# Selective state-space scan mixer followed by a routed expert feed-forward layer

A Trainium2 kernel in raw Bass, and a series of changes to it. Each change is traced through the code, then its result is given.

The kernel handles 4 batches of 256 tokens: each batch is projected, convolved, turned into step sizes, scanned over 16 states in 16 steps, gated and added to the residual. Each of 8 token tiles then passes through 10 feed-forward units, two shared and eight routed. `schedule` gives every task between a fixed prologue and the closing `flush` a time, and `one_at_a_time` builds a single `order` in which `psM` (bank `M`) and `psD`/`psB` (bank `D`) have one holder at a time. The four compute engines walk that same list, and each issues its own part of each task. Semaphore counts order the engines against each other, and rings such as `hT` with 4 slots are reused after a counted wait.

## The inputs

The reference program's inputs, by name, type and shape:

~~~text
x: float32 [4, 256, 256]
ctx_1024: float32 [4, 256, 128]
g_xattn: float32 [1]
g_ffn: float32 [1]
L0_xattn_in_proj_w: float32 [256, 128]
L0_xattn_conv_w: float32 [256, 4]
L0_xattn_conv_b: float32 [256]
L0_xattn_x_proj_w: float32 [40, 256]
L0_xattn_dt_proj_w: float32 [256, 8]
L0_xattn_dt_proj_b: float32 [256]
L0_xattn_A_log: float32 [256, 16]
L0_xattn_D: float32 [256]
L0_ffn_gate_w: float32 [8, 256]
L0_ffn_shared_wg: float32 [352, 256]
L0_ffn_shared_wu: float32 [352, 256]
L0_ffn_shared_wd: float32 [256, 352]
L0_ffn_exp_wg: float32 [8, 176, 256]
L0_ffn_exp_wu: float32 [8, 176, 256]
L0_ffn_exp_wd: float32 [8, 256, 176]
~~~

## The kernel

This version passes the check below. Parts that the changes do not touch are left out, as marked.

~~~python
from contextlib import ExitStack
import numpy as np
import concourse.bass as bass
from concourse import mybir
F32 = mybir.dt.float32
BF16 = mybir.dt.bfloat16
F32R = mybir.dt.float32r
U32 = mybir.dt.uint32
ALU = mybir.AluOpType
ACT = mybir.ActivationFunctionType
P = 128
B, L, D = 4, 256, 256
DM, DI, DS, DC, DR = 128, 256, 16, 4, 8
EH = DI // P
LH = L // P
KT = D // P
NE, FF = 8, 176
NU = NE + 2
FCAT = NU * FF
FB = (FCAT + P - 1) // P
LASTF = FCAT - (FB - 1) * P
SCALE = 2.5
EPS = 1e-5
PC_CONVW = 0
PC_CONVB = PC_CONVW + EH * DC
PC_DTB = PC_CONVB + EH
PC_D = PC_DTB + EH
PC_ALOG = PC_D + EH
PC_GX = PC_ALOG + EH * DS
PC_GF = PC_GX + 1
NPC = PC_GF + 1
XROWS = 3 * 2 * DS
XM = XROWS + DR
WARM = (6, 20, 1, 6)
PE_STATES = 8
DA_RING, DBU_RING, PROD_RING, HT_RING = 2, 3, 3, 4
STEPS = B * DS
NS = LH
HALF = DS // NS
W = NS * EH * P
TILES = B * LH
UNITS = B * LH * NU
NSPLIT = NU // 2
GROUPS = [(0, 4), (4, 8), (8, 12), (12, FB)]
NG = len(GROUPS)
def group_last_unit(g):
    return (min(GROUPS[g][1] * P, FCAT) - 1) // FF
def part_end(p):
    return (p + 1) * HALF
def step_range(m):
    b, n = divmod(m, DS)
    half, k = divmod(n, HALF)
    return b, NS * k, half * P, (half + 1) * P
AT = {"spread_c": 0.669, "keep_ends": 0.9, "scan": 0.39, "prod": 1.713}
BEFORE = {"project": 4.2, "project_out": 4.7, "tap0": 4.95, "tap1": 5.25, "tap2": 5.55, "tanh_u": 5.8,
          "silu_u": 6.1, "xproj": 7.802, "xproj_out": 8.529, "split0": 8.98, "split1": 9.2, "split2": 9.4, "dt": 9.6, "dt_out": 10.243, "soft_exp": 10.6,
          "log_1": 11.02, "soft_log": 11.2, "log_2": 11.6, "delta0": 12.485, "delta1": 13.151, "delta2": 13.574}
SHIFT = (0, 0.019, -0.078, -0.07)
BEHIND = {"skip": -0.408, "y_sum": 1.5, "gate_y": 1.726, "to_tokens": 2.226, "residual": 2.843, "stats": 3.129, "variance": 3.347,
          "norm": 3.7, "to_features": 4.27, "to_features_out": 4.937, "features_hi": 4.947, "features_lo": 4.989,
          "logits": 4.994, "logits_out": 5.188, "route": 5.4}
CHAIN_FROM = 1.3
CHAIN = (1.003, 1.144, 0.937, 1.145, 0.93, 1.152, 1.157, 1.225)
GATE = {"z_stats": 1.097, "z_norm": 4.198, "z_gate": 5.1}
WEIGHTS_FROM, WEIGHTS_EVERY = 4, 1.5
UNIT = {"up": 0, "gate": 0.026, "mul": 0.302, "hidden": 0.321}
SHARED_FROM, ROUTED_FROM = 5, -0.3
UNITS_PER_STEP = (1.149, 1.248, 1.248, 1.252, 1.248, 1.234, 1.199, 0.916)
def unit_times():
    at = []
    for unit in range(UNITS):
        t, j = divmod(unit, NU)
        time = part_end(t) + CHAIN_FROM + (SHARED_FROM - CHAIN_FROM if j < 2 else ROUTED_FROM - CHAIN_FROM) * CHAIN[t]
        if at:
            time = max(time, at[-1] + 1 / UNITS_PER_STEP[t])
        at.append(time)
    return at
def groups_after(unit, lag):
    u0 = unit - lag
    if u0 < 0 or u0 >= UNITS:
        return []
    t, j = divmod(u0, NU)
    return [NG * t + g for g in range(NG) if group_last_unit(g) == j]
DOWN_TIME = 1.9
HOLDS = {"project": ("M", "silu_u"), "xproj": ("M", "split2"), "dt": ("M", "log_2"), "y_sum": ("D", "gate_y"),
         "to_tokens": ("D", "residual"), "to_features": ("D", "to_features_out"), "logits": ("D", "route"),
         "down": ("D", "finish")}
def one_at_a_time(times):
    order, held = [], {"M": None, "D": ("gate_y", 0)}
    streams = ({task: "before" for task in BEFORE} | {task: "behind" for task in BEHIND}
               | {task: "units" for task in UNIT} | {"down": "down", "finish": "down"})
    waiting = {stream: [] for stream in ("before", "behind", "units", "down")}
    def holds(task, i):
        if task == "up":
            return ("M", "hidden") if groups_after(i, 2) else None
        return None if (task, i) == ("y_sum", 0) else HOLDS.get(task)
    def place(task, i):
        order.append((task, i))
        for bank in held:
            if held[bank] == (task, i):
                held[bank] = None
        if holds(task, i):
            bank, until = holds(task, i)
            held[bank] = (until, i)
    def may(task, i):
        if task == "down" and ("hidden", NU * i + NU + 1) not in order:
            return False
        return not holds(task, i) or held[holds(task, i)[0]] is None
    for time, task, i in times:
        if task in streams:
            waiting[streams[task]].append((task, i))
        else:
            place(task, i)
        moved = True
        while moved:
            moved = False
            for queue in waiting.values():
                while queue and may(*queue[0]):
                    place(*queue.pop(0))
                    moved = True
    assert not any(waiting.values())
    return order
def schedule():
    times = [(m + AT[task], task, m) for m in range(STEPS) for task in ("spread_c", "scan", "prod")]
    times += [(m + AT["keep_ends"], "keep_ends", m) for m in range(STEPS) if m % DS < HALF]
    times += [(DS * (b - 1) + at + SHIFT[b], task, b) for b in range(1, B) for task, at in BEFORE.items()]
    times += [(DS * b + at, task, b) for b in range(B) for task, at in GATE.items()]
    times += [(part_end(p) + CHAIN_FROM + (at - CHAIN_FROM) * CHAIN[p], task, p) for p in range(TILES)
# ... lines 129 to 131 left out
    at = unit_times()
    for unit in range(UNITS):
        times += [(at[unit] + UNIT[task], task, unit) for task in ("up", "hidden")]
        after = at[min(unit + 1, UNITS - 1)] + (unit + 1 == UNITS)
        times += [(after + UNIT[task], task, unit) for task in ("gate", "mul")]
    for t in range(TILES - 1):
        ready = at[min(NU * t + NU + 2, UNITS - 1)]
        times += [(ready - 0.001, "down", t), (ready + DOWN_TIME, "finish", t)]
    prologue = [(task, 0) for task in (
        "load", "project", "project_out", "tap0", "tap1", "tap2", "tanh_u", "silu_u", "xproj", "xproj_out", "split0",
        "dt", "split1", "split2", "dt_out", "soft_exp", "log_1", "soft_log", "log_2")]
    prologue += [("spread_b", 0), ("spread_b", 1)]
    prologue += [(task, 0) for task in ("delta0", "delta1", "delta2", "first")]
    return prologue + one_at_a_time(sorted(times)) + [("flush", UNITS), ("finish", TILES - 1)]
def mixer(nc, ctxT, x, params, w_in, w_x, w_dt, w_gate, w_up, w_down, ident_in, sel_in, out):
    order = schedule()
    with ExitStack() as stack:
        def sb(name, shape, dt=F32):
            return stack.enter_context(nc.sbuf_tensor(name, shape, dt))
        def ps(name, shape, dt=F32):
            return stack.enter_context(nc.psum_tensor(name, shape, dt))
        def sem(name):
            return stack.enter_context(nc.semaphore(name))
# ... lines 155 to 160 left out
        wg = sb("wg", [P, KT, NE])
        wup = sb("wup", [P, NU - NSPLIT, KT, 2 * FF])
        whi = sb("whi", [P, NSPLIT, KT, 2 * FF], F32R)
        wlo = sb("wlo", [P, NSPLIT, KT, 2 * FF], F32R)
# ... lines 165 to 167 left out
        zeros = sb("zeros", [P, 512], BF16)
        cwh = sb("cwh", [P, EH * DC + EH])
        aneg = sb("aneg", [P, EH * DS])
        aexp = sb("aexp", [P, EH * DS])
# ... lines 172 to 177 left out
        zrs = sb("zrs", [P, B * LH])
        zn = sb("zn", [P, LH, L])
        zt = sb("zt", [P, LH, L])
        sz = sb("sz", [P, LH, L])
        xh = sb("xh", [P, EH, L])
        u = sb("u", [P, 2, EH, L])
        xdbl = sb("xdbl", [P, L])
        parts = sb("parts", [XROWS, 2, L], BF16)
        dln = sb("dln", [P, EH, L])
        drel = sb("drel", [P, EH, L])
        dy = sb("dy", [P, EH, L])
        dnc = sb("dnc", [P, EH, L])
        dsum = dnc
        delta = sb("delta", [P, 2, EH, L])
        du = sb("du", [P, 2, EH, L])
        uD = sb("uD", [P, EH, P])
        bb = sb("bb", [P, 2, DS, L])
        dbu = sb("dbu", [P, DBU_RING, W])
        hs = sb("hs", [P, 2, W])
        prod = sb("prod", [P, PROD_RING, W])
        acc = sb("acc", [P, 2, W])
        ends = sb("ends", [P, HALF, NS * EH])
        yg = sb("yg", [P, EH, L])
        x2 = x_sb
        st2 = sb("st2", [P, LH, 6])
# ... lines 203 to 223 left out
        brows = nc.dram_tensor("brows", (B, DS, L), F32).ap()
# ... lines 225 to 261 left out
        def tile(ap):
            return ap.rearrange("p (s h l) -> p s h l", s=NS, h=EH)
        def soft(b):
            return psM[:, :] if b else psC[:, 1, :]
        def on_pe(m):
            return m < part_end(0)
        def added(m):
            if on_pe(m):
                return s_nsum, m + 1
            part, k = divmod(m - HALF, HALF)
            return s_add, (HALF - 1) * part + max(k, 1)
        def ends_of(m):
            return HALF * (m // DS) + m % HALF + 1
        def finish_delta(engine, task, i):
            if task == "delta0":
                engine.wait_ge(s_dnc, i + 1)
                engine.wait_ge(s_relu, i + 1)
                engine.tensor_tensor(dsum[:, :, :], drel[:, :, :], dnc[:, :, :], ALU.subtract).then_inc(s_del, 1)
            elif task == "delta1":
                engine.wait_ge(s_del, i + 1)
                engine.wait_ge(s_ln, i + 1)
                if i >= 2:
                    engine.wait_ge(s_dA, DS * (i - 1))
                    engine.wait_ge(s_dbu, DS * (i - 1))
                engine.tensor_tensor(delta[:, i % 2], dln[:, :, :], dsum[:, :, :], ALU.add).then_inc(s_delta, 1)
            else:
                engine.wait_ge(s_delta, i + 1)
                engine.wait_ge(s_u, i + 1)
                engine.tensor_tensor(du[:, i % 2], delta[:, i % 2], u[:, i % 2], ALU.mult).then_inc(s_du, 1)
        block = stack.enter_context(nc.Block())
# ... lines 292 to 331 left out
        def _(pe):
            psM_read, psD_read = [], []
            def take_misc(reader, value):
                if psM_read:
                    pe.wait_ge(*psM_read.pop())
                psM_read.append((reader, value))
            def take_sum(reader, value):
                if psD_read:
                    pe.wait_ge(*psD_read.pop())
                psD_read.append((reader, value))
            def down(g):
                t, q = divmod(g, NG)
                if g == 0:
# ... lines 345 to 348 left out
                for f in range(*GROUPS[q]):
                    m = P if f < FB - 1 else LASTF
                    c = (f - GROUPS[q][0]) * P
                    last = pe.matmul(psD[:, :], hT[0:m, g % HT_RING, c:c + P], wdn[0:m, f, :],
                                     start=(f == 0), stop=(f == FB - 1))
                last.then_inc(s_dn, 1)
            def spread_b(k):
                pe.wait_ge(s_parts, 1)
                for i in range(4):
                    last = pe.matmul(psU[:, k, i * P:(i + 1) * P], sel[0:XROWS, 4 * k + i, :], parts[:, 0, 0:P],
                                     start=True, stop=True)
                last.then_inc(s_bps, 1)
            def keep_warm(n):
                for _ in range(n):
                    pe.matmul(psC[:, 0, :], zeros[:, 0:P], zeros[:, :], start=True, stop=True)
            pe.wait_ge(s_blank, 1)
            keep_warm(WARM[0])
            for task, i in order:
                if i == 0 and task in ("xproj", "dt", "spread_b"):
                    keep_warm(WARM[("project", "xproj", "dt", "spread_b").index(task)])
                if task == "project":
                    take_misc(s_u, i + 1)
                    if i == 0:
                        pe.wait_ge(d_ctx0, 16)
                        pe.wait_ge(d_win, 16)
                    if i == 1:
                        pe.wait_ge(d_ctx, 16)
                    for h in range(EH):
                        last = pe.matmul(psM[:, h * L:(h + 1) * L], win[:, h * P:(h + 1) * P], ctx_sb[:, i, :],
                                         start=True, stop=True)
                    last.then_inc(s_xin, 1)
                elif task == "xproj":
                    take_misc(s_parts, i + 1)
                    if i == 0:
                        pe.wait_ge(d_wx, 16)
                    pe.wait_ge(s_u, i + 1)
                    for h in range(EH):
                        last = pe.matmul(psM[0:XM, 0:L], wx[:, h, :], u[:, i % 2, h, :], start=(h == 0), stop=(h == EH - 1))
                    last.then_inc(s_xdbl, 1)
                elif task == "dt":
                    if i == 0:
                        pe.wait_ge(d_wdt, 16)
                    else:
                        take_misc(s_dnc, i + 1)
                    pe.wait_ge(s_xd, i + 1)
                    for h in range(EH):
# ... lines 395 to 424 left out
                elif task == "y_sum":
                    half = i % LH
                    if i == 0:
                        pe.wait_ge(s_uD, 1)
                        pe.matmul(psD[:, :], ident[:, :], uD[:, :, :].rearrange("p h l -> p (h l)"),
                                  start=False, stop=True).then_inc(s_ys, 1)
                    else:
                        take_sum(s_yg, i + 1)
                        pe.wait_ge(s_uD, i + 1)
                        pe.matmul(psD[:, :], ident[:, :], uD[:, :, :].rearrange("p h l -> p (h l)"),
                                  start=True, stop=False)
                        pe.wait_ge(*added(part_end(i) - 1))
                        for j in range(NS):
                            last = pe.matmul(psD[:, :], ident[:, :], acc[:, i % 2, j * EH * P:(j + 1) * EH * P],
                                             start=False, stop=(j == NS - 1))
                        last.then_inc(s_ys, 1)
                elif task == "to_tokens":
# ... lines 442 to 455 left out
                    last.then_inc(s_hT2, 1)
                elif task == "logits":
                    take_sum(s_w, i + 1)
                    if i == 0:
                        pe.wait_ge(d_wg, 16)
                    pe.wait_ge(s_hnT, i + 1)
                    b, lh = divmod(i, LH)
                    for k in range(KT):
                        last = pe.matmul(psB[:, 0, 0:NE], hnT[:, b % 2, k, lh * P:(lh + 1) * P],
                                         wg[:, k, :], start=(k == 0), stop=(k == KT - 1))
                    last.then_inc(s_log, 1)
                if task in ("up", "flush"):
                    for unit in ([i] if task == "up" else range(UNITS, UNITS + 4)):
                        for g in groups_after(unit, 2):
                            t, q = divmod(g, NG)
                            take_misc(s_ht, g + 1)
                            pe.wait_ge(s_mul, unit - 1)
                            for f in range(*GROUPS[q]):
                                m = P if f < FB - 1 else LASTF
                                c = (f - GROUPS[q][0]) * P
                                last = pe.transpose(psM[0:m, c:c + P], hcat[:, t % 2, f * P:f * P + m], ident[:, :])
                            last.then_inc(s_tr, 1)
                        if unit < UNITS:
                            t, j = divmod(unit, NU)
                            b, lh = divmod(t, LH)
                            if unit == 0:
                                pe.wait_ge(d_wup, 16 * KT)
                            if j == 0:
                                pe.wait_ge(s_hnT, t + 1)
                            if unit >= 2:
                                pe.wait_ge(s_mul, unit - 1)
                            else:
                                pe.wait_ge(s_bb, unit + 1)
                            dst = psU[:, unit % 2, 0:2 * FF]
                            if j % 2 == 0:
                                for k in range(KT):
                                    last = pe.matmul(dst, hnT[:, b % 2, k, lh * P:(lh + 1) * P], wup[:, j // 2, k, :],
                                                     start=(k == 0), stop=(k == KT - 1))
                            else:
                                if unit == 1:
                                    pe.wait_ge(s_wlo, NSPLIT)
                                if j == 1:
                                    pe.wait_ge(s_hnlo, t + 1)
                                for k in range(KT):
                                    h_hi, h_lo = hnhi[:, t % 2, k, :], hnlo[:, t % 2, k, :]
                                    w_hi, w_lo = whi[:, j // 2, k, :], wlo[:, j // 2, k, :]
                                    pe.matmul(dst, h_hi, w_hi, start=(k == 0), stop=False)
                                    pe.matmul(dst, h_hi, w_lo, start=False, stop=False)
                                    last = pe.matmul(dst, h_lo, w_hi, start=False, stop=(k == KT - 1))
# ... lines 505 to 512 left out
        def _(act):
            act.dma_start(win[:, :], w_in).then_inc(d_win, 16)
            act.dma_start(par[:, :], params).then_inc(d_par, 16)
            def exps(m):
# ... lines 517 to 525 left out
                dst = tile(psA[:, m % DA_RING])
                if m % DS in (0, 1) and m >= DS:
                    act.copy(dst[:, :, :, 0], tile(zeros[:, 0:NS * EH])[:, :, :, 0])
                c = 1 if l0 == 0 else 0
                for j in range(NS):
                    for h in range(EH):
# ... lines 532 to 534 left out
            def copy_b(k):
                act.wait_ge(s_bps, k + 1)
                act.copy(bb[:, 0, 4 * k:4 * k + 4, 0:P], psU[:, k].rearrange("p (s l) -> p s l", l=P)).then_inc(s_bb, 1)
            for task, i in order:
                if task == "load":
                    act.preload_act_table_set("exp_and_others")
                    act.wait_ge(d_par, 16)
                    act.activation(gtanh[:, :], par[:, PC_GX:PC_GX + 2], ACT.Tanh).then_inc(s_gt, 1)
                    act.activation(aexp[:, :], par[:, PC_ALOG:PC_ALOG + EH * DS], ACT.Exp).then_inc(s_aexp, 1)
                elif task == "project_out":
                    act.wait_ge(s_xin, i + 1)
                    if i == 0:
                        act.wait_ge(s_half, 1)
                    else:
                        act.wait_ge(s_u, i)
                    for h in range(EH):
                        act.activation(xh[:, h, :], psM[:, h * L:(h + 1) * L], ACT.Identity,
                                       scale=Wh[:, h, DC - 1:DC],
                                       bias=cwh[:, EH * DC + h:EH * DC + h + 1]).then_inc(s_xh, 1)
                elif task == "tanh_u":
                    act.wait_ge(s_tap, EH * (DC - 1) * (i + 1))
                    act.activation(psM[:, :], xh[:, :, :].rearrange("p h l -> p (h l)"), ACT.Tanh).then_inc(s_tu, 1)
                    if i == 0:
                        act.preload_act_table_set("natural_log_exp_and_others")
                elif task == "xproj_out":
                    act.wait_ge(s_xdbl, i + 1)
                    if i >= 1:
                        act.wait_ge(s_dtp, i)
                        act.wait_ge(d_brow, 16 * i)
                    act.copy(xdbl[0:XM, :], psM[0:XM, 0:L]).then_inc(s_xd, 1)
                    if i >= 2:
                        act.wait_ge(s_cps, DS * (i - 1))
                    if i == 2:
                        act.wait_ge(s_bps, PE_STATES // 4)
                    act.wait_ge(s_xd, i + 1)
                    act.copy(parts[:, i % 2, :], xdbl[0:XROWS, :]).then_inc(s_hi, 1)
                elif task == "dt_out":
                    act.wait_ge(s_dtp, i + 1)
                    if i >= 1:
                        act.wait_ge(s_del, i)
                    for h in range(EH):
                        last = act.activation(drel[:, h, :], soft(i)[:, h * L:(h + 1) * L], ACT.Relu,
                                              bias=par[:, PC_DTB + h:PC_DTB + h + 1])
                    last.then_inc(s_relu, 1)
                    act.wait_ge(s_relu, i + 1)
                    for h in range(EH):
                        last = act.activation(soft(i)[:, h * L:(h + 1) * L], soft(i)[:, h * L:(h + 1) * L], ACT.Abs,
                                              bias=par[:, PC_DTB + h:PC_DTB + h + 1])
                    last.then_inc(s_abs, 1)
                elif task == "soft_exp":
                    if i >= 1:
                        act.preload_act_table_set("natural_log_exp_and_others")
                    act.wait_ge(s_abs, i + 1)
                    act.activation(soft(i), soft(i), ACT.Exp, scale=-1.0).then_inc(s_exp, 1)
                elif task == "soft_log":
                    act.wait_ge(s_dy, i + 1)
                    if i >= 1:
                        act.wait_ge(s_delta, i)
                    act.activation(dln[:, :, :].rearrange("p h l -> p (h l)"), soft(i), ACT.Ln, bias=1.0).then_inc(s_ln, 1)
                elif task == "skip":
                    b, half = divmod(i, LH)
                    act.wait_ge(s_u, b + 1)
                    if i >= 1:
                        act.wait_ge(s_ys, i)
# ... lines 599 to 623 left out
                elif task == "z_gate":
                    act.wait_ge(s_zn, LH * (i + 1))
                    act.activation(zt[:, :, :], zn[:, :, :], ACT.Tanh, scale=0.5).then_inc(s_zt, 1)
                elif task == "norm":
                    b, h = divmod(i, LH)
# ... lines 629 to 634 left out
                elif task == "to_features_out":
                    b, h = divmod(i, LH)
                    act.wait_ge(s_hT2, i + 1)
                    if b >= 2:
                        act.wait_ge(s_up, LH * NU * (b - 1))
                    c = slice(h * P, (h + 1) * P)
                    act.copy(hnT[:, b % 2, :, c], psB).then_inc(s_hnT, 1)
                elif task == "features_hi":
                    b, h = divmod(i, LH)
                    act.wait_ge(s_hnT, i + 1)
                    if i >= 2:
                        act.wait_ge(s_up, NU * (i - 1))
                    act.copy(hnhi[:, i % 2], hnT[:, b % 2, :, h * P:(h + 1) * P]).then_inc(s_hnhi, 1)
                elif task == "weights_hi":
                    if i == 0:
                        act.wait_ge(d_wst, 16 * KT)
                    act.copy(whi[:, i], staged[:, i]).then_inc(s_whi, 1)
                elif task == "logits_out":
                    act.wait_ge(s_log, i + 1)
                    act.activation(psB[:, 0, 0:NE], psB[:, 0, 0:NE], ACT.Exp, scale=-1.0).then_inc(s_rex, 1)
                elif task == "gate":
                    act.wait_ge(s_up, i + 1)
                    if i >= 2:
                        act.wait_ge(s_ag, i - 1)
                    act.activation(tg[:, i % 2, :], psU[:, i % 2, 0:FF], ACT.Tanh, scale=0.5).then_inc(s_tanh, 1)
                if task in ("hidden", "flush"):
                    for unit in ([i] if task == "hidden" else range(UNITS, UNITS + 4)):
                        for g in groups_after(unit, 2):
                            q = g % NG
                            act.wait_ge(s_tr, g + 1)
                            if g >= HT_RING:
                                act.wait_ge(s_dn, g - HT_RING + 1)
                            full = sum(1 for f in range(*GROUPS[q]) if f < FB - 1) * P
                            last = act.copy(hT[:, g % HT_RING, 0:full], psM[:, 0:full])
                            if q == NG - 1:
                                last = act.copy(hT[0:LASTF, g % HT_RING, full:full + P], psM[0:LASTF, full:full + P])
                            last.then_inc(s_ht, 1)
        @block.vector
        def _(dve):
            links = [0]
            def link(ins):
                links[0] += 1
                ins.then_inc(s_chain, 1)
                dve.wait_ge(s_chain, links[0])
            def mul(unit):
                t, j = divmod(unit, NU)
                b, lh = divmod(t, LH)
                if unit == 0:
                    dve.wait_ge(s_wlo, NSPLIT)
                if j == 0 and t >= 2:
                    dve.wait_ge(s_tr, NG * (t - 1))
                dve.wait_ge(s_ag, unit + 1)
                dst = hcat[:, t % 2, j * FF:(j + 1) * FF]
                up = psU[:, unit % 2, FF:2 * FF]
                if j < 2:
                    last = dve.tensor_tensor(dst, ag[:, unit % 2, :], up, ALU.mult)
                else:
                    if j == 2:
                        dve.wait_ge(s_w, t + 1)
                    last = dve.scalar_tensor_tensor(dst, up, wtok[:, b % 2, lh, j - 2:j - 1], ag[:, unit % 2, :],
                                                    ALU.mult, ALU.mult)
                last.then_inc(s_mul, 1)
            def after_last():
                dve.wait_ge(s_chain, links[0])
            def chained(ins):
                links[0] += 1
                ins.then_inc(s_chain, 1)
            for task, i in order:
                if task == "load":
# ... lines 704 to 712 left out
                    dve.tensor_scalar(aneg[:, :], aexp[:, :], -1.0, None, ALU.mult).then_inc(s_aneg, 1)
                elif task in ("tap0", "tap1", "tap2"):
                    k = int(task[-1])
                    back = DC - 1 - k
                    dve.wait_ge(s_xh, EH * (i + 1))
                    if i == 0:
                        dve.wait_ge(s_half, 1)
                    for h in range(EH):
                        if k >= 1:
                            dve.wait_ge(s_tap, EH * ((DC - 1) * i + k - 1) + h + 1)
                        dve.scalar_tensor_tensor(xh[:, h, back:L], psM[:, h * L:(h + 1) * L - back],
                                                 Wh[:, h, k:k + 1], xh[:, h, back:L],
                                                 ALU.mult, ALU.add).then_inc(s_tap, 1)
                elif task == "silu_u":
                    dve.wait_ge(s_tu, i + 1)
                    if i >= 2:
                        dve.wait_ge(s_uD, LH * (i - 1))
                        dve.wait_ge(s_du, i - 1)
                    dve.scalar_tensor_tensor(u[:, i % 2], psM.rearrange("p (h l) -> p h l", h=EH), 1.0, xh[:, :, :], ALU.add,
                                             ALU.mult).then_inc(s_u, 1)
                elif task[:-1] == "split":
                    m1, m2 = 2 * 2 * DS, 2 * DS
                    if task == "split0":
                        dve.wait_ge(s_hi, i + 1)
                        dve.tensor_tensor(psM[0:m1, 0:L], psM[0:m1, 0:L], parts[0:m1, i % 2, :], ALU.subtract).then_inc(s_rest, 1)
                    elif task == "split1":
                        dve.wait_ge(s_rest, i + 1)
                        chained(dve.tensor_copy(parts[0:m1, i % 2, :], psM[0:m1, 0:L]))
                    else:
                        after_last()
                        dve.tensor_tensor(parts[0:m2, i % 2, :], psM[0:m2, 0:L], parts[0:m2, i % 2, :],
                                          ALU.subtract).then_inc(s_parts, 1)
                elif task == "log_1":
                    dve.wait_ge(s_exp, i + 1)
                    if i >= 1:
                        dve.wait_ge(s_del, i)
                    dve.tensor_scalar(dy[:, :, :].rearrange("p h l -> p (h l)"), soft(i), 1.0, None,
                                      ALU.add).then_inc(s_dy, 1)
                elif task == "log_2":
                    dve.wait_ge(s_dy, i + 1)
                    dve.wait_ge(s_ln, i + 1)
                    if i >= 1:
                        dve.wait_ge(s_delta, i)
                    dve.scalar_tensor_tensor(dnc[:, :, :].rearrange("p h l -> p (h l)"),
                                             dy[:, :, :].rearrange("p h l -> p (h l)"), -1.0, soft(i), ALU.add,
                                             ALU.subtract).then_inc(s_dnc, 1)
                elif task[:-1] == "delta" and i == 0:
                    finish_delta(dve, task, i)
                elif task == "scan":
# ... lines 762 to 768 left out
                    if l0 == 0:
                        dve.tensor_tensor_scan(hs[:, i % 2], psA[:, i % DA_RING], dbu[:, i % DBU_RING], 0.0,
                                               ALU.mult, ALU.add).then_inc(s_scan, 1)
                    else:
                        dve.wait_ge(s_ends, ends_of(i))
# ... lines 774 to 811 left out
                elif task == "residual":
# ... lines 813 to 817 left out
                    dve.scalar_tensor_tensor(x2[:, b, h].rearrange("p (k d) -> p k d", k=EH), psB, gates[:, 0:1],
                                             x_sb[:, b, h].rearrange("p (k d) -> p k d", k=EH), ALU.mult,
                                             ALU.add).then_inc(s_x2, 1)
                elif task == "stats":
                    b, h = divmod(i, LH)
# ... lines 823 to 830 left out
                elif task == "route":
# ... lines 832 to 843 left out
                    if i >= 2 * LH:
                        dve.wait_ge(s_mul, NU * (i - 2 * LH + 1))
                    dve.tensor_scalar(wtok[:, b % 2, h, :], psB[:, 0, 3 * NE:4 * NE], rden[:, 0:1], SCALE, ALU.mult,
                                      ALU.mult).then_inc(s_w, 1)
# ... lines 848 to 853 left out
                elif task == "finish":
# ... lines 855 to 858 left out
                    dve.scalar_tensor_tensor(outb[:, i % 2, :], psD[:, :], gates[:, 1:2],
                                             x2[:, b, lh, :], ALU.mult, ALU.add).then_inc(s_fin, 1)
        @block.gpsimd
        def _(pool):
# ... lines 863 to 879 left out
            for task, i in order:
# ... lines 881 to 887 left out
                elif task == "prod" and not on_pe(i) and i % HALF:
# ... lines 889 to 894 left out
                    else:
                        pool.wait_ge(*added(i - 1))
                        before = acc[:, p % 2]
                    pool.tensor_tensor(acc[:, p % 2], before, prod[:, i % PROD_RING], ALU.add).then_inc(s_add, 1)
                elif task == "z_stats":
                    pool.wait_ge(s_zmv, LH * (i + 1))
                    if i == 0:
                        pool.wait_ge(s_mh, 1)
                    c = slice(i * LH, (i + 1) * LH)
                    pool.tensor_scalar(zve[:, c], zmv[:, c, 1], EPS, None, ALU.add).then_inc(s_zve, 1)
                    pool.wait_ge(s_zve, i + 1)
                    pool.tensor_tensor(zrs[:, c], zve[:, c], minus_half[:, c], ALU.pow).then_inc(s_zrs, 1)
# ... lines 907 to 918 left out
                elif task == "variance":
# ... lines 920 to 922 left out
                    if i >= 2:
                        pool.wait_ge(s_hn, i - 1)
                    pool.tensor_scalar(ve2[:, r], mv2[:, r, 1], EPS, None, ALU.add).then_inc(s_ve2, 1)
                    pool.wait_ge(s_ve2, i + 1)
                    pool.tensor_tensor(rs2[:, r], ve2[:, r], minus_half[:, 0:1], ALU.pow).then_inc(s_rs2, 1)
# ... lines 928 to 931 left out
def kernel(**inputs):
# ... lines 933 to 936 left out
    def halves(w):
        return w.reshape(w.shape[0], -1, P).transpose(2, 1, 0)
    def channels(w):
        return w.reshape(EH, P, -1).transpose(1, 0, 2).reshape(P, -1)
# ... lines 941 to 965 left out
    args = [nc.dram_tensor(k, v.shape, mybir.dt.from_np(v.dtype), kind="ExternalInput").ap() for k, v in arrays.items()]
    out = nc.dram_tensor("out_0", (B, L, D), F32, kind="ExternalOutput").ap()
# ... lines 968 to 970 left out
~~~

## The check

Each version is built for the chip and then run in the instruction-level simulator with its race detector on. The run must end, and the outputs must be finite and agree with the reference within bounds. A version can fail by a data race (a PSUM bank conflict among them), a semaphore race, a deadlock, NaN or inf, wrong values, a read of memory that it has not written, or a refusal by the build. The simulator fills memory that was never written with NaN and refuses most reads of bytes that still belong to an earlier tile.

## Change 1, to the kernel above

~~~diff
--- before.py
+++ after.py
@@ -52,8 +52,8 @@
     half, k = divmod(n, HALF)
     return b, NS * k, half * P, (half + 1) * P
 AT = {"spread_c": 0.669, "keep_ends": 0.9, "scan": 0.39, "prod": 1.713}
-BEFORE = {"project": 4.2, "project_out": 4.7, "tap0": 4.95, "tap1": 5.25, "tap2": 5.55, "tanh_u": 5.8,
-          "silu_u": 6.1, "xproj": 7.802, "xproj_out": 8.529, "split0": 8.98, "split1": 9.2, "split2": 9.4, "dt": 9.6, "dt_out": 10.243, "soft_exp": 10.6,
+BEFORE = {"project": 3.496, "project_out": 4.382, "tap0": 4.519, "tap1": 5.199, "tap2": 7.081, "tanh_u": 7.435,
+          "silu_u": 7.735, "xproj": 7.802, "xproj_out": 8.529, "split0": 8.98, "split1": 9.2, "split2": 9.4, "dt": 9.6, "dt_out": 10.243, "soft_exp": 10.6,
           "log_1": 11.02, "soft_log": 11.2, "log_2": 11.6, "delta0": 12.485, "delta1": 13.151, "delta2": 13.574}
 SHIFT = (0, 0.019, -0.078, -0.07)
 BEHIND = {"skip": -0.408, "y_sum": 1.5, "gate_y": 1.726, "to_tokens": 2.226, "residual": 2.843, "stats": 3.129, "variance": 3.347,
@@ -103,8 +103,6 @@
             bank, until = holds(task, i)
             held[bank] = (until, i)
     def may(task, i):
-        if task == "down" and ("hidden", NU * i + NU + 1) not in order:
-            return False
         return not holds(task, i) or held[holds(task, i)[0]] is None
     for time, task, i in times:
         if task in streams:
~~~

The change moves the scheduled times of `project` through `silu_u` in `BEFORE`, and removes the test in `may` that held each `down` until a given `hidden` was in `order`. Two things are to be checked: whether every `down` still comes after the `up` and `hidden` tasks that fill its `hT` groups, and whether `psM`, held from `project` to `silu_u`, keeps one user at a time.

`groups_after(unit, 2)` gives tile 0's groups 0 to 3 to units 4, 7, 10 and 11. `up` 10 transposes group 2 and brings `s_tr` to 3; `hidden` 10 copies it into `hT` and brings `s_ht` to 3. `unit_times` puts `up` 10 at 21.645, and `down` 0 is due at 23.247. `project` 2, due at 19.418, takes `M` once `hidden` 7 is placed at 19.424 and keeps it until `silu_u` 2 at 23.657. `up` 10 needs `M` and stays queued. `down` 0 needs only `D`, which `route` 1 freed at 21.990, so it is placed first.

On the tensor engine, `down` reaches group 2 with `s_ht` at 2 and needs 3. The scalar engine's `hidden` 10 stands at `act.wait_ge(s_tr, g + 1)`, needing 3. That count comes from `up` 10, behind `down` on the tensor engine's queue, which closes the circle.

`psM` keeps one user: `take_misc(s_u, i + 1)` and the `HOLDS` entry both last to `silu_u`, its final reader.

Verdict: it deadlocks.

Result: the version deadlocked.

~~~text
DeadlockException: Deadlock detected!
simulate(): machine quiescent with 34 timeline(s) still parked — deadlock:
  core 0 I-1614: parked on SemWait { wait: SyncWait { sync_type: semaphore, id: 189, ant_name: Some("s_tr"), wait_mode: sem_ge_imm, wait_value: Some(3), wait_reg: None }, receive_overhead_ns: 8 }
  core 0 I-1616: parked on DeviceAcquire { device: Engine { engine: Activation, component: WAIT_STAGE }, role: OTHER, parts: DeviceParts { mask: 65535, mode: 0 } }
  core 0 I-2759: parked on SemWait { wait: SyncWait { sync_type: semaphore, id: 186, ant_name: Some("s_tanh"), wait_mode: sem_ge_imm, wait_value: Some(11), wait_reg: None }, receive_overhead_ns: 7 }
  core 0 I-2761: parked on DeviceAcquire { device: Engine { engine: DVE, component: WAIT_STAGE }, role: OTHER, parts: DeviceParts { mask: 65535, mode: 0 } }
[cut]
~~~

## Change 2, to the kernel above

~~~diff
--- before.py
+++ after.py
@@ -582,8 +582,6 @@
                                               bias=par[:, PC_DTB + h:PC_DTB + h + 1])
                     last.then_inc(s_abs, 1)
                 elif task == "soft_exp":
-                    if i >= 1:
-                        act.preload_act_table_set("natural_log_exp_and_others")
                     act.wait_ge(s_abs, i + 1)
                     act.activation(soft(i), soft(i), ACT.Exp, scale=-1.0).then_inc(s_exp, 1)
                 elif task == "soft_log":
@@ -658,7 +656,7 @@
                         act.wait_ge(s_ag, i - 1)
                     act.activation(tg[:, i % 2, :], psU[:, i % 2, 0:FF], ACT.Tanh, scale=0.5).then_inc(s_tanh, 1)
                 if task in ("hidden", "flush"):
-                    for unit in ([i] if task == "hidden" else range(UNITS, UNITS + 4)):
+                    for unit in (i,):
                         for g in groups_after(unit, 2):
                             q = g % NG
                             act.wait_ge(s_tr, g + 1)
~~~

The change drops the `preload_act_table_set` call ahead of `soft_exp`, and makes the scalar engine's `flush` handle only unit `UNITS` rather than four units. Two things are to be checked: whether `Exp` and `Ln` of later batches run with a table set that contains them, and whether `s_ht` reaches every count that the tensor engine waits for on the last `hT` groups.

`soft_exp` runs `ACT.Exp` and `soft_log` runs `ACT.Ln`; the dropped line only preloaded `natural_log_exp_and_others`. The Trainium skill's page "ScalarE: Activation LUTs" states that a pass of the compiler back end puts a load before every activation that needs one. Both functions keep their tables, so the first place holds.

The schedule has one entry `("flush", UNITS)`, so `i` is 80. `groups_after(80, 2)` looks back to unit 78 and returns group 30; `groups_after(81, 2)` looks back to unit 79 and returns group 31. The `hidden` tasks copy groups 0 to 29, the scalar engine's `flush` now adds group 30 alone, and `s_ht` ends at 31.

The tensor engine's `flush` still runs units 80 to 83 and transposes both groups, bringing `s_tr` to 32. The `down` matmuls of group 31, `f` 12 and 13, read `hT` slot 31 % 4 = 3 and need `s_ht` at 32. No instruction left adds to it. `s_dn` stays at 31, and `finish` 7 never gets a closed `psD`.

Verdict: it deadlocks.

Result: the version deadlocked.

~~~text
DeadlockException: Deadlock detected!
simulate(): machine quiescent with 13 timeline(s) still parked — deadlock:
  Core 0: PE is stuck at I-1307 (Matmult, kernel.py:352): s_ht (Sem190) is 31 and must be >= 32. Everything found on this core that adds to it has run; ACT I-2316 (TensorCopy, kernel.py:666) is the last in program order.
  Core 0: PL is stuck at I-4199 (EventSemaphore, just after kernel.py:912): barrier_Pool_Activation_PE_DVE_SP_gather (Sem96) is 1 and must be >= 4. PE I-4192 (Drain, just after kernel.py:352) would add 1, but comes 3 instructions after I-1307, where PE is stuck; 2 more instructions would add to it.
[cut]
~~~

## Change 3, to the kernel above

~~~diff
--- before.py
+++ after.py
@@ -82,7 +82,7 @@
     t, j = divmod(u0, NU)
     return [NG * t + g for g in range(NG) if group_last_unit(g) == j]
 DOWN_TIME = 1.9
-HOLDS = {"project": ("M", "silu_u"), "xproj": ("M", "split2"), "dt": ("M", "log_2"), "y_sum": ("D", "gate_y"),
+HOLDS = {"project": ("M", "tap2"), "xproj": ("M", "split2"), "dt": ("M", "log_2"), "y_sum": ("D", "gate_y"),
          "to_tokens": ("D", "residual"), "to_features": ("D", "to_features_out"), "logits": ("D", "route"),
          "down": ("D", "finish")}
 def one_at_a_time(times):
@@ -103,8 +103,6 @@
             bank, until = holds(task, i)
             held[bank] = (until, i)
     def may(task, i):
-        if task == "down" and ("hidden", NU * i + NU + 1) not in order:
-            return False
         return not holds(task, i) or held[holds(task, i)[0]] is None
     for time, task, i in times:
         if task in streams:
@@ -187,7 +185,7 @@
         drel = sb("drel", [P, EH, L])
         dy = sb("dy", [P, EH, L])
         dnc = sb("dnc", [P, EH, L])
-        dsum = dnc
+        dsum, tu = dnc, drel
         delta = sb("delta", [P, 2, EH, L])
         du = sb("du", [P, 2, EH, L])
         uD = sb("uD", [P, EH, P])
@@ -367,7 +365,7 @@
                 if i == 0 and task in ("xproj", "dt", "spread_b"):
                     keep_warm(WARM[("project", "xproj", "dt", "spread_b").index(task)])
                 if task == "project":
-                    take_misc(s_u, i + 1)
+                    take_misc(s_tap, EH * (DC - 1) * (i + 1))
                     if i == 0:
                         pe.wait_ge(d_ctx0, 16)
                         pe.wait_ge(d_win, 16)
@@ -553,7 +551,9 @@
                                        bias=cwh[:, EH * DC + h:EH * DC + h + 1]).then_inc(s_xh, 1)
                 elif task == "tanh_u":
                     act.wait_ge(s_tap, EH * (DC - 1) * (i + 1))
-                    act.activation(psM[:, :], xh[:, :, :].rearrange("p h l -> p (h l)"), ACT.Tanh).then_inc(s_tu, 1)
+                    if i >= 1:
+                        act.wait_ge(s_del, i)
+                    act.activation(tu[:, :, :], xh[:, :, :], ACT.Tanh).then_inc(s_tu, 1)
                     if i == 0:
                         act.preload_act_table_set("natural_log_exp_and_others")
                 elif task == "xproj_out":
@@ -570,8 +570,7 @@
                     act.copy(parts[:, i % 2, :], xdbl[0:XROWS, :]).then_inc(s_hi, 1)
                 elif task == "dt_out":
                     act.wait_ge(s_dtp, i + 1)
-                    if i >= 1:
-                        act.wait_ge(s_del, i)
+                    act.wait_ge(s_u, i + 1)
                     for h in range(EH):
                         last = act.activation(drel[:, h, :], soft(i)[:, h * L:(h + 1) * L], ACT.Relu,
                                               bias=par[:, PC_DTB + h:PC_DTB + h + 1])
@@ -728,7 +727,7 @@
                     if i >= 2:
                         dve.wait_ge(s_uD, LH * (i - 1))
                         dve.wait_ge(s_du, i - 1)
-                    dve.scalar_tensor_tensor(u[:, i % 2], psM.rearrange("p (h l) -> p h l", h=EH), 1.0, xh[:, :, :], ALU.add,
+                    dve.scalar_tensor_tensor(u[:, i % 2], tu[:, :, :], 1.0, xh[:, :, :], ALU.add,
                                              ALU.mult).then_inc(s_u, 1)
                 elif task[:-1] == "split":
                     m1, m2 = 2 * 2 * DS, 2 * DS
~~~

The change writes the `tanh_u` result to `tu`, an alias of `drel`, releases `psM` after `tap2`, and removes the `down` test from `may`. Two things are to be checked: whether the waits on `s_del` and `s_u` keep the uses of `drel` as `tu` and as the Relu output apart, and whether each `down` follows the `up` and `hidden` tasks that supply its `hT` groups.

`delta0` reads `drel` as the Relu output and adds 1 to `s_del` per batch. `tanh_u` writes the same bytes as `tu` only after `act.wait_ge(s_del, i)`, so batches up to i − 1 have been read. `silu_u` reads `tu` and brings `s_u` to i + 1, and `dt_out` writes `drel` after `act.wait_ge(s_u, i + 1)`. The two uses alternate. Both waits look back in `order`: `delta0` 1 is at 12.504, `tanh_u` 2 at 21.722.

The projection in `psM` is last read by `tap2`. `s_tap` gains 2 × 3 = 6 per batch, the count `take_misc` now uses, and the taps themselves wait for `project_out` through `s_xh`.

`tap2` 2 frees `M` at 21.472. `up` 10 follows at 21.645 and `hidden` 11 at 22.768, before `down` 0 at 23.247. `hidden` 21 at 30.780 precedes `down` 1 at 31.260. `tap2` 3 is at 37.480, `hidden` 31 at 38.788, `down` 2 at 39.265. After `log_2` 3 at 43.530 only units hold `M`; they are at least 0.798 apart and `hidden` trails `up` by 0.321.

Verdict: it passes the check.

Result: the version passed the check.

## Change 4, to the kernel above

~~~diff
--- before.py
+++ after.py
@@ -52,8 +52,8 @@
     half, k = divmod(n, HALF)
     return b, NS * k, half * P, (half + 1) * P
 AT = {"spread_c": 0.669, "keep_ends": 0.9, "scan": 0.39, "prod": 1.713}
-BEFORE = {"project": 4.2, "project_out": 4.7, "tap0": 4.95, "tap1": 5.25, "tap2": 5.55, "tanh_u": 5.8,
-          "silu_u": 6.1, "xproj": 7.802, "xproj_out": 8.529, "split0": 8.98, "split1": 9.2, "split2": 9.4, "dt": 9.6, "dt_out": 10.243, "soft_exp": 10.6,
+BEFORE = {"project": 3.496, "project_out": 4.382, "tap0": 4.519, "tap1": 5.199, "tap2": 7.081, "tanh_u": 7.435,
+          "silu_u": 7.735, "xproj": 7.802, "xproj_out": 8.529, "split0": 8.98, "split1": 9.2, "split2": 9.4, "dt": 9.6, "dt_out": 10.243, "soft_exp": 10.6,
           "log_1": 11.02, "soft_log": 11.2, "log_2": 11.6, "delta0": 12.485, "delta1": 13.151, "delta2": 13.574}
 SHIFT = (0, 0.019, -0.078, -0.07)
 BEHIND = {"skip": -0.408, "y_sum": 1.5, "gate_y": 1.726, "to_tokens": 2.226, "residual": 2.843, "stats": 3.129, "variance": 3.347,
@@ -570,8 +570,7 @@
                     act.copy(parts[:, i % 2, :], xdbl[0:XROWS, :]).then_inc(s_hi, 1)
                 elif task == "dt_out":
                     act.wait_ge(s_dtp, i + 1)
-                    if i >= 1:
-                        act.wait_ge(s_del, i)
+                    act.wait_ge(s_u, i + 1)
                     for h in range(EH):
                         last = act.activation(drel[:, h, :], soft(i)[:, h * L:(h + 1) * L], ACT.Relu,
                                               bias=par[:, PC_DTB + h:PC_DTB + h + 1])
~~~

The change moves the scheduled times of `project` through `silu_u` in `BEFORE`, and makes `dt_out` wait on `s_u` instead of `s_del`. Two things are to be checked: whether the previous batch's `delta0` has read `drel` before `dt_out` overwrites it, and whether the longer hold on `psM` leaves an order in which no engine waits for work queued behind another wait.

`delta0` of batch i − 1 reads `drel` and brings `s_del` to i; `delta1` waits for that count before writing `delta`. For i = 1 both run on the vector engine in the prologue, ahead of `silu_u` 1. For i = 2, `scan` 16 at 16.390 reads `psA` and `dbu`, built from batch 1's `delta` and `du`. The vector engine's queue is strict FIFO, so `silu_u` 2 at 23.657 starts behind that scan, and `s_u` 3 comes after `delta0` 1. `scan` 32 at 32.390 likewise precedes `silu_u` 3 at 39.665. The wait `act.wait_ge(s_u, i + 1)` therefore covers the read.

`project` 2 holds `M` from 19.424 to `silu_u` 2, so `up` 10 and `up` 11 queue. `down` 0 falls due at 23.247, but `may` refuses it until `("hidden", 11)` is in `order`. `silu_u` 2 frees `M`, the units up to `hidden` 11 are placed, then `down` 0. In batch 3, `down` 2, due at 39.265, is refused until `hidden` 31 is placed after `silu_u` 3. Each of these waits names a task placed earlier in the one list.

Verdict: it passes the check.

Result: the version passed the check.

## Change 5, to the kernel above

~~~diff
--- before.py
+++ after.py
@@ -570,8 +570,7 @@
                     act.copy(parts[:, i % 2, :], xdbl[0:XROWS, :]).then_inc(s_hi, 1)
                 elif task == "dt_out":
                     act.wait_ge(s_dtp, i + 1)
-                    if i >= 1:
-                        act.wait_ge(s_del, i)
+                    act.wait_ge(s_u, i + 1)
                     for h in range(EH):
                         last = act.activation(drel[:, h, :], soft(i)[:, h * L:(h + 1) * L], ACT.Relu,
                                               bias=par[:, PC_DTB + h:PC_DTB + h + 1])
~~~

The change replaces the wait on `s_del` in `dt_out`, made for every batch but the first, with a wait on `s_u` for the current batch. Two things are to be checked: whether another wait orders the previous batch's `delta0` read of `drel` before the new Relu write, and whether the `s_u` count awaited is reached by work that does not depend on this `dt_out`.

`drel` of batch i − 1 is read by `delta0`, which raises `s_del` to i, and `delta1` waits for `s_del` before it produces `delta`. Batch 0's `delta0` and `delta1` sit on the vector engine, before `silu_u` 1. For batch 1, `scan` 16 consumes `psA` and `dbu`, which derive from `delta[:, 1]` and `du[:, 1]`; it is placed at 16.390, and `silu_u` 2 at 22.022. For batch 2 the pair is `scan` 32 at 32.390 and `silu_u` 3 at 38.030. The Trainium skill's page "PSUM — Partial Sum Buffer" calls the VectorE queue strict FIFO. `silu_u` i thus starts only once a scan of batch i − 1 has had its inputs, so `s_u` at i + 1 implies that `drel` was read.

`s_u` gains 1 per `silu_u`. That task needs `tanh_u` i through `s_tu`, and for i ≥ 2 also `s_uD` and `s_du` counts of batches up to i − 2. All stand earlier in `order` than `dt_out` i, whose `BEFORE` entry is 10.243. `xproj` i already waits for the same `s_u` count before `dt` i can follow, so the new wait adds no circle.

Verdict: it passes the check.

Result: the version passed the check.

## Change 6, on top of change 3

~~~diff
--- before.py
+++ after.py
@@ -52,8 +52,8 @@
     half, k = divmod(n, HALF)
     return b, NS * k, half * P, (half + 1) * P
 AT = {"spread_c": 0.669, "keep_ends": 0.9, "scan": 0.39, "prod": 1.713}
-BEFORE = {"project": 4.2, "project_out": 4.7, "tap0": 4.95, "tap1": 5.25, "tap2": 5.55, "tanh_u": 5.8,
-          "silu_u": 6.1, "xproj": 7.802, "xproj_out": 8.529, "split0": 8.98, "split1": 9.2, "split2": 9.4, "dt": 9.6, "dt_out": 10.243, "soft_exp": 10.6,
+BEFORE = {"project": 3.496, "project_out": 4.382, "tap0": 4.519, "tap1": 5.199, "tap2": 7.081, "tanh_u": 7.435,
+          "silu_u": 7.735, "xproj": 7.802, "xproj_out": 8.529, "split0": 8.98, "split1": 9.2, "split2": 9.4, "dt": 9.6, "dt_out": 10.243, "soft_exp": 10.6,
           "log_1": 11.02, "soft_log": 11.2, "log_2": 11.6, "delta0": 12.485, "delta1": 13.151, "delta2": 13.574}
 SHIFT = (0, 0.019, -0.078, -0.07)
 BEHIND = {"skip": -0.408, "y_sum": 1.5, "gate_y": 1.726, "to_tokens": 2.226, "residual": 2.843, "stats": 3.129, "variance": 3.347,
@@ -570,7 +570,8 @@
                     act.copy(parts[:, i % 2, :], xdbl[0:XROWS, :]).then_inc(s_hi, 1)
                 elif task == "dt_out":
                     act.wait_ge(s_dtp, i + 1)
-                    act.wait_ge(s_u, i + 1)
+                    if i >= 1:
+                        act.wait_ge(s_del, i)
                     for h in range(EH):
                         last = act.activation(drel[:, h, :], soft(i)[:, h * L:(h + 1) * L], ACT.Relu,
                                               bias=par[:, PC_DTB + h:PC_DTB + h + 1])
~~~

The change moves the scheduled times of `project` through `silu_u` in `BEFORE`, and makes `dt_out` wait on `s_del` instead of `s_u`. Two things are to be checked: whether `silu_u` has read `tu` before `dt_out` writes the same bytes as `drel`, and whether every `down` stays behind the `up` and `hidden` tasks that fill its `hT` groups.

`silu_u` i reads `tu` and brings `s_u` to i + 1. The tensor engine's `xproj` i has `pe.wait_ge(s_u, i + 1)` and then raises `s_xdbl` to i + 1. The scalar engine's `xproj_out` i has `act.wait_ge(s_xdbl, i + 1)`, and it stands before `dt_out` i, at 8.529 against 10.243, on one in-order queue. The Relu write to `drel` therefore follows the read of `tu`. In the other direction, `tanh_u` keeps `act.wait_ge(s_del, i)`, so the previous `delta0` has read `drel` before `tu` is written.

`M` is held from `project` to `tap2`. In batch 2 that lasts until 23.003; `up` 10 through `hidden` 11, the last due at 22.768, are all queued by then and placed at once. `down` 0 is due at 23.247. In batch 3 `tap2` is at 39.011, `hidden` 31 was due at 38.788, and `down` 2 comes at 39.265. `down` 1 at 31.260 follows `hidden` 21 at 30.780, with no batch holding `M` since `log_2` 2. After `log_2` 3 at 43.530 no batch holds `M`, and each `hidden` trails its `up` by 0.321 within a spacing of at least 0.798.

Verdict: it passes the check.

Result: the version passed the check.
